# A change to a kernel

A Trainium2 kernel in Tile. Each change is traced through the code before it is run; then its result is given, and at the end why.

## The kernel

This version passes the check below. Parts that the changes do not touch are left out, as marked.

~~~python
import math
from contextlib import ExitStack, contextmanager
import numpy as np
import concourse.bass as bass
import concourse.tile as tile
from concourse import mybir
from concourse._compat import with_exitstack
F32 = mybir.dt.float32
BF16 = mybir.dt.bfloat16
I32 = mybir.dt.int32
AF = mybir.ActivationFunctionType
ALU = mybir.AluOpType
AX = mybir.AxisListType
PSUM = bass.MemoryType.PSUM
P = 128
S = 64
C = 4
B = 8
GT = C * P
NEG = -1.0e30
MAGIC = 12582912.0
E = 8
_CONST = {}
def _constants():
    p = np.arange(P)
    parts = []
    def put(name, a):
        a = np.asarray(a, np.float32)
        at = sum(x.shape[1] for x in parts)
        _CONST[name] = slice(at, at + a.shape[1])
        parts.append(a)
    put("ident", np.eye(P))
    put("causal", np.where(np.arange(S)[None, :] <= (p % S)[:, None], 0.0, NEG))
    head = p // 8
    qgroup = (head >> 3) * 2 + ((head >> 1) & 1)
    kgroup = ((head >> 2) & 1) * 2 + (head & 1)
    put("mq", (qgroup[:, None] == np.arange(4)[None, :]) / math.sqrt(8.0))
    put("mk", kgroup[:, None] == np.arange(4)[None, :])
    put("parity", (p // S)[:, None] == (np.arange(16) & 1)[None, :])
    put("iota", np.broadcast_to(np.arange(S), (P, S)))
    put("rel", np.broadcast_to(np.arange(5), (P, 5)))
    put("rank", np.broadcast_to(E - np.arange(E), (P, E)))
    put("nhalf", np.full((P, C), -0.5))
    put("ones", np.ones((P, P)))
    return np.concatenate(parts, axis=1).astype(np.float32)
_CONSTANTS = _constants()
@with_exitstack
def tile_decoder(ctx: ExitStack, tc: tile.TileContext, w: dict, const: bass.AP, out: bass.AP, layers: int = 3):
    nc = tc.nc
    V, A, G, T = nc.vector, nc.scalar, nc.gpsimd, nc.tensor
    n_seq = w["x"].shape[0]
    NG = n_seq // B
    NC = NG * C
    assert n_seq % B == 0 and NC <= P
    cpool = ctx.enter_context(tc.tile_pool(name="cpool", bufs=1))
    small = ctx.enter_context(tc.tile_pool(name="small", bufs=3))
    psum = ctx.enter_context(tc.tile_pool(name="psum", bufs=1, space=PSUM))
    dram = ctx.enter_context(tc.tile_pool(name="dram", bufs=1, space=bass.MemoryType.DRAM))
    BANKS = {"a": 3, "b": 3, "c": 2}
    PIPELINE = {"u": 2, "fT": 6, "qm": 3, "km": 2, "sco": 5, "pT": 2, "o": 2, "sel": 2, "r2": 2, "r2T": 2, "ctxT": 5}
    BUFS = {}
    counter = [0]
    pools = {}
    @contextmanager
    def layer_pools(name, side, bufs=2):
        with ExitStack() as scope:
            mp = scope.enter_context(tc.tile_pool(name=f"{name}_w", bufs=1, side=side))
            pools["work"] = scope.enter_context(tc.tile_pool(name=f"{name}_t", bufs=bufs, side=side))
            yield mp
    def bank(tag, dtype=F32):
        counter[0] += 1
        return psum.tile([P, 512], dtype, tag=tag, bufs=BANKS[tag], name=f"ps{tag}{counter[0]}")
    def mm(o, lhsT, rhs, start=True, stop=True):
        T.matmul(o, lhsT=lhsT, rhs=rhs, start=start, stop=stop)
    def evac(i, o, src):
        if i % 2:
            A.copy(o, src)
        else:
            V.tensor_copy(o, src)
    def sm(shape, name, bufs=None):
        counter[0] += 1
        return small.tile(shape, F32, tag=name, name=f"{name}_{counter[0]}", bufs=bufs)
    def wk(shape, name, dtype=F32, bufs=None):
        counter[0] += 1
        return pools["work"].tile(shape, dtype, tag=name, name=f"{name}_{counter[0]}", bufs=bufs)
    xf = w["x"].rearrange("b s d -> (b s) d")
    of = out.rearrange("b s d -> (b s) d")
    cf = w["ctx_1024"].rearrange("b s d -> (b s) d")
    def tokens(ap, g):
        return ap[g * GT : (g + 1) * GT, :].rearrange("(c p) d -> p c d", p=P)
    cst = cpool.tile([P, const.shape[1]], F32, tag="cst", name="cst")
    nc.sync.dma_start(cst, const)
    k = {name: cst[:, at] for name, at in _CONST.items()}
    ident = k["ident"]
    identb = cpool.tile([P, P], BF16, tag="identb", name="identb")
    V.tensor_copy(identb, ident)
    xs = []
    for g in range(NG):
        xg = cpool.tile([P, C, P], F32, tag=f"x{g}", name=f"x{g}")
        nc.sync.dma_start(xg, tokens(xf, g))
        xs.append(xg)
    ctxT = [None] * NG
    rows = [
        ("norm1_w", w["L0_attn_norm1_w"]),
        ("norm2_w", w["L0_attn_norm2_w"]),
        ("gate_w", w["L0_attn_norm_gate_w"]),
        ("conv_b", w["L0_attn_conv_b"][0:256]),
        ("mlp_b1", w["L0_attn_mlp_b1"]),
        ("qkv_b", w["L1_attn_Wqkv_b"]),
        ("conv1_b", w["L1_attn_conv_b"]),
        ("moe_b1", w["L1_ffn_b1"].rearrange("e h -> (e h)")),
    ]
    n_rows = sum(v.shape[0] // P for _, v in rows)
    vrow = cpool.tile([n_rows, P], F32, tag="vrow", name="vrow")
    vec = {}
    at = 0
    vcol = cpool.tile([P, n_rows], F32, tag="vcol", name="vcol")
    for name, v in rows:
        r = v.shape[0] // P
        nc.sync.dma_start(vrow[at : at + r, :], v.rearrange("(r p) -> r p", p=P))
        vec[name] = vcol[:, at : at + r]
        at += r
    pv = bank("a")
    T.transpose(pv[:, :n_rows], vrow, ident[:n_rows, :n_rows])
    V.tensor_copy(vcol, pv[:, :n_rows])
    def broadcast(pool, name, ap, n):
        t = pool.tile([P, n], F32, tag=f"bc_{name}", name=f"bc_{name}")
        nc.sync.dma_start(t, ap.partition_broadcast(P))
        return t
    def load(name, shape, ap, pool):
        t = pool.tile(shape, F32, tag=name, name=name)
        nc.sync.dma_start(t, ap)
        return t
    def rsqrt(o, src, mul, eps):
        t = sm([P, C], "rsq")
        G.tensor_scalar(t, src, mul, eps, ALU.mult, ALU.add)
        G.tensor_tensor(o, t, k["nhalf"], ALU.pow)
    def moments(X):
        mv = sm([P, C, 2], "mv")
        st = sm([P, C, 6], "st")
        for c in range(C):
            V.bn_stats(st[:, c, :], X[:, c, :])
            V.bn_aggr(mv[:, c, :], st[:, c, :])
        return mv
    def layernorm(X):
        mv = moments(X)
        rstd = sm([P, C], "rstd")
        rsqrt(rstd, mv[:, :, 1], 1.0, 1e-5)
        u = wk([P, C, P], "u", bufs=BUFS.get("u"))
        for c in range(C):
            V.tensor_scalar(u[:, c, :], X[:, c, :], mv[:, c, 0:1], rstd[:, c : c + 1], ALU.subtract, ALU.mult)
        return u
    def transposed(X, name, i=0, tag="a"):
        pt = bank(tag)
        for c in range(C):
            T.transpose(pt[:, c * P : (c + 1) * P], X[:, c, :], ident)
        o = wk([P, GT], name, bufs=BUFS.get(name))
        evac(i, o, pt)
        return o
    def weight_T(o, src, n, i=0):
        pt = bank("a")
        for r in range(n):
            T.transpose(pt[:, r * P : (r + 1) * P], src[:, r, :], ident)
        evac(i, o, pt[:, : n * P].rearrange("p (r d) -> p r d", d=P))
    def mamba():
        with layer_pools("mamba", "left") as mp:
            def mt(shape, name):
                return mp.tile(shape, F32, tag=name, name=name)
# ... lines 169 to 177 left out
            for i in range(2):
                rows, of = slice(32 * i, 32 * i + 16), slice(256 + 16 * i, 272 + 16 * i)
                V.tensor_copy(wbc[:, rows], win[:, 512 + 16 * i : 528 + 16 * i])
                nc.sync.dma_start(tbc[rows, :], w["L0_attn_conv_w"][of, :])
                nc.sync.dma_start(bcb[rows, :], w["L0_attn_conv_b"][of].unsqueeze(1))
            wout = load("wout", [P, 2, P], w["L0_attn_W_out"].rearrange("(b p) d -> p b d", p=P), mp)
            for b in range(2):
# ... lines 185 to 198 left out
            steps = dram.tile([NC * 4, P], F32, tag="steps", name="steps")
            hT, mvs, r1s = [], [], []
            dt = mt([P, NC, 4], "dt")
            for g in range(NG):
                X = xs[g]
# ... lines 204 to 216 left out
                for c in range(C):
                    V.tensor_scalar(h[:, c, :], X[:, c, :], mv[:, c, 0:1], rs[:, c : c + 1], ALU.subtract, ALU.mult)
                pt = bank("a")
                for c in range(C):
                    T.transpose(pt[:, c * P : (c + 1) * P], h[:, c, :], ident)
                ht = mt([P, GT], f"hT{g}")
                A.copy(ht, pt)
# ... lines 224 to 226 left out
                V.tensor_tensor(
                    dt[:, g * C : (g + 1) * C, :],
                    pd[:, : C * 4].rearrange("p (c h) -> p c h", h=4),
                    dtb.unsqueeze(1).to_broadcast([P, C, 4]),
                    ALU.add,
                )
                hT.append(ht)
                mvs.append(mv)
                r1s.append(r1)
            e1 = mt([P, NC, 4], "e1")
            A.activation(e1, dt, AF.Abs)
            A.activation(e1, e1, AF.Exp, scale=-1.0)
            nega = mt([P, 4], "nega")
            A.activation(nega, alog, AF.Exp)
            V.tensor_scalar(nega, nega, -1.0, None, ALU.mult)
            wp = mt([P, NC, 4], "wp")
# ... lines 243 to 246 left out
            V.tensor_scalar(fix, wp, -1.0, None, ALU.add)
            V.tensor_tensor(fix, e1, fix, ALU.subtract)
            V.reciprocal(wp, wp)
            V.tensor_tensor(fix, fix, wp, ALU.mult)
            V.tensor_tensor(lw, lw, fix, ALU.add)
            V.tensor_scalar(dt, dt, 0.0, None, ALU.max)
            V.tensor_tensor(dt, dt, lw, ALU.add)
            a = mt([P, NC, 4], "a")
            V.tensor_tensor(a, dt, nega.unsqueeze(1).to_broadcast([P, NC, 4]), ALU.mult)
            V.tensor_copy(eye4, ident.unsqueeze(1).to_broadcast([P, 4, P]))
            A.activation(a, a, AF.Exp)
            per = P // 4
            for n0 in range(0, NC, per):
                m = min(per, NC - n0)
                pt = bank("a")
                T.transpose(pt[: m * 4, 0:P], a[:, n0 : n0 + m, :].rearrange("p n h -> p (n h)"), ident)
                rows = wk([P, P], "arows")
                V.tensor_copy(rows[: m * 4], pt[: m * 4, 0:P])
                V.memset(rows[: m * 4].rearrange("p (b s) -> p b s", s=S)[:, :, 0:1], 0.0)
                nc.sync.dma_start(steps[n0 * 4 : (n0 + m) * 4, :], rows[: m * 4])
            def conv(o, y, raw, n, tap, bias):
                r3 = raw.rearrange("p (b s) -> p b s", s=S)
                y3 = y.rearrange("p (b s) -> p b s", s=S)
                A.activation(y[:n], raw[:n], AF.Identity, scale=tap[:, 2:3], bias=bias)
                for t, d in ((1, 1), (0, 2)):
                    V.scalar_tensor_tensor(
                        y3[:n, :, d:S], r3[:n, :, 0 : S - d], tap[:, t : t + 1], y3[:n, :, d:S], ALU.mult, ALU.add
                    )
                for p0, p1, at in o:
                    A.activation(at, y[p0:p1], AF.Silu)
            def project(g):
# ... lines 278 to 295 left out
                for b in range(2):
                    pz = bank("a")
                    mm(pz, win[:, b * P : (b + 1) * P], hT[g])
                    A.activation(zs[:, b, :], pz, AF.Silu)
                return da, xc, bT, cT, zs
            def recur(g, da, xc, bT, cT, zs):
                pys = [bank("c") for _ in range(2)]
# ... lines 303 to 353 left out
                X = xs[g]
# ... lines 355 to 372 left out
            def mlp(g, v):
                vT = transposed(v, "vT", 1, "b")
                hid = wk([P, 4, GT], "hid")
                for b in range(4):
                    ph = bank("a")
                    mm(ph, w1[:, b * P : (b + 1) * P], vT)
                    A.activation(hid[:, b, :], ph, AF.Silu, bias=vec["mlp_b1"][:, b : b + 1])
                po = bank("b")
                for c in range(C):
                    for b in range(4):
                        mm(po[:, c * P : (c + 1) * P], hid[:, b, c * P : (c + 1) * P], w2[:, b, :], b == 0, b == 3)
                V.tensor_tensor(xs[g], xs[g], po.rearrange("p (c d) -> p c d", c=C), ALU.add)
# ... lines 385 to 390 left out
    def pointers(mp):
        def nat(key):
            t = wk([P, P], "natw", bufs=2)
            nc.sync.dma_start(t, w[f"L0_xattn_{key}"])
            return t
# ... lines 396 to 405 left out
        woT = mp.tile([P, 1, P], F32, tag="woT", name="woT")
        weight_T(woT, nat("Wout").unsqueeze(1), 1)
        wqk = mp.tile([P, 2, P], F32, tag="wqk", name="wqk")
        wvo = mp.tile([P, 2, P], F32, tag="wvo", name="wvo")
# ... lines 410 to 415 left out
        pi = mp.tile([NC, P], I32, tag="pi", name="pi")
        nc.sync.dma_start(pi, w["itok_BxS_0_4092"].rearrange("(c b) s -> c (b s)", b=2))
        pf = mp.tile([NC, P], F32, tag="pf", name="pf")
# ... lines 419 to 421 left out
        idx = mp.tile([P, 3, NC], F32, tag="idx", name="idx")
# ... lines 423 to 426 left out
        def group(g):
# ... lines 428 to 459 left out
            for n in range(3):
                V.tensor_tensor(
                    hot[:, n],
                    k["iota"].unsqueeze(1).to_broadcast([P, C, S]),
                    idx[:, n, g * C : (g + 1) * C].unsqueeze(2).to_broadcast([P, C, S]),
                    ALU.is_equal,
                )
            rid = sm([P, C], "rid")
            pick = wk([P, C, S], "pick")
            V.tensor_tensor(pick, idg, hot[:, 0], ALU.mult)
            V.tensor_reduce(rid, pick, AX.X, ALU.add)
            yield
            uT = transposed(layernorm(xs[g]), "fT", 1)
            yield
            psc = bank("c")
            for b in range(B):
                mm(
                    psc[(b % 2) * S : (b % 2) * S + S, (b // 2) * P : (b // 2) * P + P],
                    uT[:, b * S : (b + 1) * S],
                    kT[:, b].rearrange("p i s -> p (i s)"),
                )
            s3 = sm([P, 3, 2, C], "s3")
            sc4 = psc.rearrange("p (c i s) -> p c i s", c=C, i=2)
            for n in range(3):
                sel = wk([P, 2, C, S], "sel", bufs=BUFS["sel"])
                V.tensor_tensor(
                    sel,
                    sc4.rearrange("p c i s -> p i c s"),
                    hot[:, n].unsqueeze(1).to_broadcast([P, 2, C, S]),
                    ALU.mult,
                )
                V.tensor_reduce(s3[:, n], sel, AX.X, ALU.add)
            yield
            rel, v1, v2 = (s3[:, n, 0, :] for n in range(3))
            cand = sm([P, 6, C], "cand")
            msk = sm([P, 6, C], "msk")
            dif = sm([P, C], "dif")
            V.tensor_tensor(cand[:, 0], v1, v2, ALU.add)
            V.tensor_tensor(cand[:, 1], v1, v2, ALU.max)
            V.tensor_scalar(cand[:, 2], v1, -1.0, None, ALU.mult)
            V.tensor_tensor(cand[:, 3], cand[:, 2], v2, ALU.max)
            V.tensor_tensor(dif, v1, v2, ALU.subtract)
            V.scalar_tensor_tensor(cand[:, 4], dif, -1.0, dif, ALU.mult, ALU.max)
            V.tensor_copy(cand[:, 5], rel)
            V.tensor_tensor(
                msk[:, 0:5],
                rid.unsqueeze(1).to_broadcast([P, 5, C]),
                k["rel"].unsqueeze(2).to_broadcast([P, 5, C]),
                ALU.is_equal,
            )
            V.tensor_reduce(msk[:, 5], msk[:, 0:5].rearrange("p r c -> p c r"), AX.X, ALU.add)
            V.tensor_scalar(msk[:, 5], msk[:, 5], -1.0, 1.0, ALU.mult, ALU.add)
            V.tensor_tensor(cand, cand, msk, ALU.mult)
            V.tensor_reduce(s3[:, 0, 0, :], cand.rearrange("p r c -> p c r"), AX.X, ALU.add)
            yield
            by = s3.rearrange("p n i c -> p (i c) n")
            m3 = sm([P, 2 * C], "m3")
            V.tensor_reduce(m3, by, AX.X, ALU.max)
            s3f = s3.rearrange("p n i c -> p n (i c)")
            V.tensor_tensor(s3f, s3f, m3.unsqueeze(1).to_broadcast([P, 3, 2 * C]), ALU.subtract)
            A.activation(s3f, s3f, AF.Exp)
            V.tensor_reduce(m3, by, AX.X, ALU.add)
            V.reciprocal(m3, m3)
            V.tensor_tensor(s3f, s3f, m3.unsqueeze(1).to_broadcast([P, 3, 2 * C]), ALU.mult)
            yield
            att = wk([P, C, 2, S], "att")
            tmp = [att, wk([P, C, 2, S], "att1"), wk([P, C, 2, S], "att2")]
            for i in range(2):
                for n in range(3):
                    (G if n == 1 else V).tensor_tensor(
                        tmp[n][:, :, i, :],
                        hot[:, n],
                        s3[:, n, i, :].unsqueeze(2).to_broadcast([P, C, S]),
                        ALU.mult,
                    )
            G.tensor_tensor(att, att, tmp[1], ALU.add)
            G.tensor_tensor(att, att, tmp[2], ALU.add)
            yield
            aT = transposed(att.rearrange("p c i s -> p c (i s)"), "fT", 1, "b")
            po = bank("c")
            for b in range(B):
# ... lines 541 to 545 left out
            V.tensor_tensor(xs[g], xs[g], po.rearrange("p (c d) -> p c d", c=C), ALU.add)
        return group
    def ternary(mp):
        b1 = broadcast(mp, "ffn_b1", w["L0_ffn_b1"], 512)
        b2 = broadcast(mp, "ffn_b2", w["L0_ffn_b2"], P)
        def ternary_weight(name, nat):
            tot = sm([P, 1], "wtot")
            V.tensor_reduce(tot, nat, AX.XY, ALU.add, apply_absolute_value=True)
            pw = bank("a")
            mm(pw[:, 0:1], k["ones"], tot)
            ws = mp.tile([P, 1], F32, tag=f"ws{name}", name=f"ws{name}")
            V.tensor_scalar(ws, pw[:, 0:1], 1.0 / 65536.0, 1e-5, ALU.mult, ALU.max)
            rw = sm([P, 1], "rw")
            V.reciprocal(rw, ws)
            V.tensor_scalar(nat, nat, rw, MAGIC, ALU.mult, ALU.add)
            V.tensor_scalar(nat, nat, -MAGIC, 1.0, ALU.add, ALU.min)
            q = wk([P, 4, P], "r", BF16)
            V.tensor_scalar(q, nat, -1.0, None, ALU.max)
            pt = bank("b", BF16)
            for r in range(4):
                T.transpose(pt[:, r * P : (r + 1) * P], q[:, r, :], identb)
            qT = mp.tile([P, 4, P], BF16, tag=f"qT{name}", name=f"qT{name}")
            V.tensor_copy(qT, pt.rearrange("p (r d) -> p r d", d=P))
            V.tensor_scalar(ws, ws, 1.0 / 127.0, None, ALU.mult)
            return qT, ws
        def natural(ap):
            t = wk([P, 4, P], "sco", bufs=BUFS["sco"])
            nc.sync.dma_start(t, ap)
            return t
        q1, ws1 = ternary_weight("1", natural(w["L0_ffn_W1"].rearrange("(b p) d -> p b d", p=P)))
        q2, ws2 = ternary_weight("2", natural(w["L0_ffn_W2"].rearrange("d (b h) -> d b h", b=4)))
        def scales(mx, ws):
            V.tensor_scalar(mx, mx, 1e-5, None, ALU.max)
            inv = sm([P, C], "inv")
            V.reciprocal(inv, mx)
            V.tensor_scalar(inv, inv, 127.0, None, ALU.mult)
            back = sm([P, C], "back")
            V.tensor_scalar(back, mx, ws, None, ALU.mult)
            return inv, back
        def group(g):
            u = layernorm(xs[g])
            yield
            mx = sm([P, C], "mx")
            V.tensor_reduce(mx, u, AX.X, ALU.max, apply_absolute_value=True)
            inv, back = scales(mx, ws1)
            for c in range(C):
                V.tensor_scalar(u[:, c, :], u[:, c, :], inv[:, c : c + 1], MAGIC, ALU.mult, ALU.add)
# ... lines 593 to 598 left out
            A.copy(rT, pt)
            yield
            h = wk([P, C, 512], "h")
            for c in range(C):
# ... lines 603 to 605 left out
                if c % 2:
                    yield
            A.activation(h, h, AF.Gelu)
            yield
            mx2 = sm([P, C], "mx")
            V.tensor_reduce(mx2, h, AX.X, ALU.max, apply_absolute_value=True)
            inv2, back2 = scales(mx2, ws2)
            G.tensor_tensor(xs[g], xs[g], b2.unsqueeze(1).to_broadcast([P, C, P]), ALU.add)
            po = bank("c")
            for c in range(C):
                V.tensor_scalar(h[:, c, :], h[:, c, :], inv2[:, c : c + 1], MAGIC, ALU.mult, ALU.add)
                r2 = wk([P, 512], "r2", BF16, bufs=BUFS["r2"])
                V.tensor_scalar(r2, h[:, c, :], -MAGIC, None, ALU.add)
                pt = bank("b", BF16)
                for b in range(4):
                    T.transpose(pt[:, b * P : (b + 1) * P], r2[:, b * P : (b + 1) * P], identb)
                r2T = wk([P, 512], "r2T", BF16, bufs=BUFS["r2T"])
                A.copy(r2T, pt)
                for b in range(4):
                    mm(po[:, c * P : (c + 1) * P], r2T[:, b * P : (b + 1) * P], q2[:, b, :], b == 0, b == 3)
                yield
            for c in range(C):
                V.scalar_tensor_tensor(
                    xs[g][:, c, :],
                    po[:, c * P : (c + 1) * P],
                    back2[:, c : c + 1],
                    xs[g][:, c, :],
                    ALU.mult,
                    ALU.add,
                )
        return group
    def spread(o, src, scale, bias, engines):
        s3 = src.rearrange("p (b s) -> p b s", s=S)
        for i in range(4):
            if engines[i] == "a":
                A.activation(
                    o[:, :, i, :],
                    s3,
                    AF.Identity,
                    scale=scale[:, i : i + 1],
                    bias=0.0 if bias is None else bias[:, i : i + 1],
                )
            elif bias is None:
                V.tensor_scalar(o[:, :, i, :], s3, scale[:, i : i + 1], None, ALU.mult)
            else:
                V.tensor_scalar(o[:, :, i, :], s3, scale[:, i : i + 1], bias[:, i : i + 1], ALU.mult, ALU.add)
    def values(v9, srcT, wv):
        for half in range(2):
            pvv = bank("a")
            for j in range(4):
                b = half * 4 + j
                for i in range(2):
                    mm(pvv[i * S : (i + 1) * S, j * P : (j + 1) * P], srcT[:, b * S : (b + 1) * S], wv)
            V.tensor_tensor(
                v9[:, half * 4 : half * 4 + 4, :, 0:8],
                pvv.rearrange("p (b h d) -> p b h d", b=4, h=16),
                k["parity"].unsqueeze(1).unsqueeze(3).to_broadcast([P, 4, 16, 8]),
                ALU.mult,
            )
    def attend(qm, km, v9, mask):
        o = wk([P, C, 16, 8], "o", bufs=BUFS["o"])
        def weights(b):
            psc = bank("b")
            for gg in range(2):
                mm(
                    psc[:, gg * 256 : (gg + 1) * 256],
                    qm[:, b, 2 * gg : 2 * gg + 2, :].rearrange("p g q -> p (g q)"),
                    km[:, b].rearrange("p j s -> p (j s)"),
                )
            sco = wk([P, 8, S], "sco", bufs=BUFS["sco"])
            V.tensor_tensor(
                sco,
                psc.rearrange("p (h s) -> p h s", s=S),
                mask(b).unsqueeze(1).to_broadcast([P, 8, S]),
                ALU.add,
            )
            mx = sm([P, 8], "amx", bufs=6)
            V.tensor_reduce(mx, sco, AX.X, ALU.max)
            G.tensor_tensor(sco, sco, mx.unsqueeze(2).to_broadcast([P, 8, S]), ALU.subtract)
            A.activation(sco, sco, AF.Exp)
            return sco
        def means(b, sco, pav):
            ppt = bank("a")
            for i in range(4):
                T.transpose(
                    ppt[:, i * P : (i + 1) * P],
                    sco[:, 2 * i : 2 * i + 2, :].rearrange("p j s -> p (j s)"),
                    ident,
                )
            pT = wk([P, 512], "pT", bufs=BUFS["pT"])
            A.copy(pT, ppt)
            half = b % 2
            for i in range(4):
                for g2 in range(2):
                    n = i * 2 + g2
                    mm(
                        pav[half * S : (half + 1) * S, n * 18 : (n + 1) * 18],
                        pT[:, i * P + g2 * S : i * P + (g2 + 1) * S],
                        v9[:, b, 2 * n : 2 * n + 2, :].rearrange("p h d -> p (h d)"),
                    )
        ahead = 2
        ready = [weights(b) for b in range(ahead)]
        yield
        for b in range(B):
            if b + ahead < B:
                ready.append(weights(b + ahead))
            if b % 2 == 0:
                pav = bank("c")
            means(b, ready[b], pav)
            if b % 2:
                av = pav[:, 0:144].rearrange("p (h d) -> p h d", d=9)
                rs = sm([P, 16], "ars")
                V.reciprocal(rs, av[:, :, 8])
                V.tensor_tensor(
                    o[:, b // 2], av[:, :, 0:8], rs.unsqueeze(2).to_broadcast([P, 16, 8]), ALU.mult
                )
            yield
        return o.rearrange("p c h d -> p c (h d)")
    def value_tiles(mp, name, n):
        tiles = []
        for i in range(n):
            v9 = mp.tile([P, B, 16, 9], F32, tag=f"v9_{name}{i}", name=f"v9_{name}{i}")
            V.tensor_copy(v9[:, :, :, 8], k["parity"].unsqueeze(1).to_broadcast([P, B, 16]))
            tiles.append(v9)
        return tiles
    def causal(mp):
        def natural(shape, ap):
            t = wk(shape, "sco", bufs=BUFS["sco"])
            nc.sync.dma_start(t, ap)
            return t
        nat = natural([P, 3, P], w["L1_attn_Wqkv_w"].rearrange("(r p) d -> p r d", p=P))
        wqkv = mp.tile([P, 3, P], F32, tag="wqkv", name="wqkv")
        weight_T(wqkv, nat, 3)
        nat = natural([P, P, 3], w["L1_attn_conv_w"])
        wconv = mp.tile([P, 3, P], F32, tag="wconv", name="wconv")
        natk = wk([P, 3, P], "sco", bufs=BUFS["sco"])
        V.tensor_copy(natk, nat.rearrange("p i t -> p t i"))
        weight_T(wconv, natk, 3, 1)
        nat = natural([P, P], w["L1_attn_out_w"])
        wo = mp.tile([P, 1, P], F32, tag="wo", name="wo")
        weight_T(wo, nat.unsqueeze(1), 1)
        ob = broadcast(mp, "out_b", w["L1_attn_out_b"], P)
        bias = mp.tile([P, 3, 4], F32, tag="bias", name="bias")
        V.tensor_scalar(bias[:, 0], k["mq"], vec["qkv_b"][:, 0:1], None, ALU.mult)
        V.tensor_scalar(bias[:, 1], k["mk"], vec["qkv_b"][:, 1:2], None, ALU.mult)
        V.tensor_scalar(bias[:, 2], k["mq"], vec["conv1_b"][:, 0:1], None, ALU.mult)
        v9s = value_tiles(mp, "a", 2)
        def group(g):
            uT = transposed(layernorm(xs[g]), "fT", 1)
            yield
            G.tensor_tensor(xs[g], xs[g], ob.unsqueeze(1).to_broadcast([P, C, P]), ALU.add)
            qm = wk([P, B, 4, S], "qm", bufs=BUFS["qm"])
            pq = bank("a")
            mm(pq, wqkv[:, 0, :], uT)
            spread(qm, pq, k["mq"], bias[:, 0], "aavv")
            yield
            km = wk([P, B, 4, S], "km", bufs=BUFS["km"])
            pk = bank("a")
            mm(pk, wqkv[:, 1, :], uT)
            spread(km, pk, k["mk"], bias[:, 1], "aavv")
            yield
            v9 = v9s[g % 2]
            values(v9, uT, wqkv[:, 2, :])
            yield
            def context(q):
                o = yield from attend(q, km, v9, lambda b: k["causal"])
                pt = bank("a")
                for c in range(C):
                    T.transpose(pt[:, c * P : (c + 1) * P], o[:, c, :], ident)
                oT = wk([P, GT], "fT", bufs=BUFS["fT"])
                V.tensor_scalar(oT, pt, vec["qkv_b"][:, 2:3], None, ALU.add)
                return oT
            oT = yield from context(qm)
            pq2 = bank("a")
            i3 = oT.rearrange("p (b s) -> p b s", s=S)
            o3 = pq2.rearrange("p (b s) -> p b s", s=S)
            mm(pq2, wconv[:, 1, :], oT, True, False)
            mm(o3[:, :, 1:S], wconv[:, 0, :], i3[:, :, 0 : S - 1], False, False)
            mm(o3[:, :, 0 : S - 1], wconv[:, 2, :], i3[:, :, 1:S], False, True)
            qm2 = wk([P, B, 4, S], "qm", bufs=BUFS["qm"])
            spread(qm2, pq2, k["mq"], bias[:, 2], "aavv")
            yield
            oT2 = yield from context(qm2)
            po = bank("a")
            for c in range(C):
                mm(po[:, c * P : (c + 1) * P], oT2[:, c * P : (c + 1) * P], wo[:, 0, :])
            V.tensor_tensor(xs[g], xs[g], po.rearrange("p (c d) -> p c d", c=C), ALU.add)
        return group
    def cross(mp):
        wq = load("x_wq", [P, P], w["L1_xattn_wq"].rearrange("h n d -> h (n d)"), mp)
        wkk = load("x_wk", [P, P], w["L1_xattn_wk"].rearrange("h n d -> h (n d)"), mp)
        wv = load("x_wv", [P, P], w["L1_xattn_wv"].rearrange("h n d -> h (n d)"), mp)
        wo = load("x_wo", [P, P], w["L1_xattn_wo"].rearrange("n d h -> (n d) h"), mp)
        v9s = value_tiles(mp, "x", 1)
        def group(g):
            mask = wk([P, B, S], "mask")
            for i in range(2):
                nc.sync.dma_start(
                    mask[i * S : (i + 1) * S],
                    w["mask_Bx1xSxS2_ff0"][g * B : (g + 1) * B].rearrange("b o q s -> q (b o) s"),
                )
            uT = transposed(layernorm(xs[g]), "fT", 1)
            yield
            qm = wk([P, B, 4, S], "qm", bufs=BUFS["qm"])
            pq = bank("a")
            mm(pq, wq, uT)
            spread(qm, pq, k["mq"], None, "aavv")
            yield
            km = wk([P, B, 4, S], "km", bufs=BUFS["km"])
            pk = bank("a")
            mm(pk, wkk, ctxT[g])
            spread(km, pk, k["mk"], None, "aavv")
            yield
            v9 = v9s[0]
            values(v9, ctxT[g], wv)
            yield
            o = yield from attend(qm, km, v9, lambda b: mask[:, b, :])
            oT = transposed(o, "fT")
            po = bank("a")
            for c in range(C):
                mm(po[:, c * P : (c + 1) * P], oT[:, c * P : (c + 1) * P], wo)
            V.tensor_tensor(xs[g], xs[g], po.rearrange("p (c d) -> p c d", c=C), ALU.add)
        return group
    def pipeline():
        BUFS.update(PIPELINE)
        with layer_pools("mid", "left", 1) as mp:
            stages = [stage(mp) for stage in (pointers, ternary, causal, cross)]
            pieces = (8, 9, 24, 13)
            for t in range(NG + len(stages) - 1):
                running = []
                for i, stage in enumerate(stages):
                    if 0 <= t - i < NG:
                        running.append([0, i, stage(t - i)])
                while running:
                    n = min(range(len(running)), key=lambda j: (running[j][0] + 0.5) / pieces[running[j][1]])
                    running[n][0] += 1
                    if next(running[n][2], running) is running:
                        running.pop(n)
        BUFS.clear()
    def experts():
        with layer_pools("moe", "right") as mp:
            gw = load("gate_W", [P, E], w["L1_ffn_gate_W"], mp)
            w1 = load("moe_w1", [P, E, 256], w["L1_ffn_W1"].rearrange("e d h -> d e h"), mp)
            w2 = load("moe_w2", [P, E, 2, P], w["L1_ffn_W2"].rearrange("e (b p) d -> p e b d", p=P), mp)
            b2 = load("moe_b2", [E, P], w["L1_ffn_b2"], mp)
            def over(ap):
                return ap.unsqueeze(2).to_broadcast([P, C, E])
            for g in range(NG):
                X = xs[g]
# ... lines 855 to 861 left out
                m = sm([P, 3, C], "gm")
                V.tensor_reduce(m[:, 0], lg, AX.X, ALU.max)
                V.tensor_tensor(gates, lg, over(m[:, 0]), ALU.subtract)
                A.activation(gates, gates, AF.Exp)
                V.tensor_reduce(m[:, 0], gates, AX.X, ALU.add)
                V.reciprocal(m[:, 0], m[:, 0])
                V.tensor_tensor(gates, gates, over(m[:, 0]), ALU.mult)
                one = sm([P, 2, C, E], "one")
                top = sm([P, C], "top")
                for n in range(2):
                    V.tensor_reduce(m[:, n], gates, AX.X, ALU.max)
                    V.tensor_tensor(one[:, n], gates, over(m[:, n]), ALU.is_equal)
                    V.tensor_tensor(one[:, n], one[:, n], k["rank"].unsqueeze(1).to_broadcast([P, C, E]), ALU.mult)
                    V.tensor_reduce(top, one[:, n], AX.X, ALU.max)
                    V.tensor_tensor(one[:, n], one[:, n], over(top), ALU.is_equal)
                    if n == 0:
# ... lines 878 to 894 left out
                for c in range(C):
                    T.transpose(pt[:E, c * P : (c + 1) * P], cw[:, c, :], ident)
                cT = wk([E, GT], "cwT")
                V.tensor_copy(cT, pt[:E, :])
# ... lines 899 to 902 left out
                for e in range(E):
                    hid = wk([P, 2, GT], "ehid", bufs=3)
                    for b in range(2):
                        ph = bank("a")
                        mm(ph, w1[:, e, b * P : (b + 1) * P], uT)
                        A.activation(hid[:, b, :], ph, AF.Relu, bias=vec["moe_b1"][:, 2 * e + b : 2 * e + b + 1])
                    po = bank("c")
                    for c in range(C):
# ... lines 911 to 931 left out
def kernel(**inputs):
    import concourse.bacc as bacc
    from concourse.bass_utils import run_bass_kernel_spmd
    nc = bacc.Bacc("TRN2", target_bir_lowering=False, num_devices=1)
    arrays, w = {}, {}
    for name, a in inputs.items():
        a = np.ascontiguousarray(a)
        a = a.reshape(1) if a.ndim == 0 else a
        arrays[f"in_{name}"] = a
        w[name] = nc.dram_tensor(f"in_{name}", a.shape, mybir.dt.from_np(a.dtype), kind="ExternalInput").ap()
    arrays["in_constants"] = _CONSTANTS
    const = nc.dram_tensor("in_constants", _CONSTANTS.shape, F32, kind="ExternalInput").ap()
    out = nc.dram_tensor("out_0", inputs["x"].shape, F32, kind="ExternalOutput").ap()
    with tile.TileContext(nc) as tc:
        tile_decoder(tc, w, const, out)
    r = run_bass_kernel_spmd(nc, [arrays], core_ids=[0])
    return r.results[0]["out_0"]
~~~

## The check

Each version is built for the chip and then run in the instruction-level simulator with its race detector on. The run must end, and the outputs must be finite and agree with the reference within bounds. A version can fail by a data race, a semaphore race, a deadlock, NaN or inf, wrong values, a read of memory that it has not written, or a refusal by the build. The simulator fills memory that was never written with NaN and refuses most reads of bytes that still belong to an earlier tile. Tile gives a tile its slot at its first write; tiles of one tag take their slots in the order in which the code first writes them, while other ready work may be reordered; a deadlock over slots is found when the kernel is built.

## Change 1, to the kernel above

~~~diff
--- before.py
+++ after.py
@@ -32,10 +32,8 @@
     put("ident", np.eye(P))
     put("causal", np.where(np.arange(S)[None, :] <= (p % S)[:, None], 0.0, NEG))
     head = p // 8
-    qgroup = (head >> 3) * 2 + ((head >> 1) & 1)
-    kgroup = ((head >> 2) & 1) * 2 + (head & 1)
-    put("mq", (qgroup[:, None] == np.arange(4)[None, :]) / math.sqrt(8.0))
-    put("mk", kgroup[:, None] == np.arange(4)[None, :])
+    put("mq", (((head >> 1) & 1)[:, None] == np.arange(2)[None, :]) / math.sqrt(8.0))
+    put("mk", (head & 1)[:, None] == np.arange(2)[None, :])
     put("parity", (p // S)[:, None] == (np.arange(16) & 1)[None, :])
     put("iota", np.broadcast_to(np.arange(S), (P, S)))
     put("rel", np.broadcast_to(np.arange(5), (P, 5)))
@@ -56,8 +54,8 @@
     small = ctx.enter_context(tc.tile_pool(name="small", bufs=3))
     psum = ctx.enter_context(tc.tile_pool(name="psum", bufs=1, space=PSUM))
     dram = ctx.enter_context(tc.tile_pool(name="dram", bufs=1, space=bass.MemoryType.DRAM))
-    BANKS = {"a": 3, "b": 3, "c": 2}
-    PIPELINE = {"u": 2, "fT": 6, "qm": 3, "km": 2, "sco": 5, "pT": 2, "o": 2, "sel": 2, "r2": 2, "r2T": 2, "ctxT": 5}
+    BANKS = {"a": 2, "b": 4, "c": 2}
+    PIPELINE = {"u": 2, "fT": 6, "qm": 3, "km": 2, "sco": 10, "pT": 2, "o": 2, "sel": 2, "r2": 2, "r2T": 2, "ctxT": 5}
     BUFS = {}
     counter = [0]
     pools = {}
@@ -636,7 +634,7 @@
         return group
     def spread(o, src, scale, bias, engines):
         s3 = src.rearrange("p (b s) -> p b s", s=S)
-        for i in range(4):
+        for i in range(len(engines)):
             if engines[i] == "a":
                 A.activation(
                     o[:, :, i, :],
@@ -664,32 +662,41 @@
             )
     def attend(qm, km, v9, mask):
         o = wk([P, C, 16, 8], "o", bufs=BUFS["o"])
-        def weights(b):
-            psc = bank("b")
-            for gg in range(2):
-                mm(
-                    psc[:, gg * 256 : (gg + 1) * 256],
-                    qm[:, b, 2 * gg : 2 * gg + 2, :].rearrange("p g q -> p (g q)"),
-                    km[:, b].rearrange("p j s -> p (j s)"),
-                )
-            sco = wk([P, 8, S], "sco", bufs=BUFS["sco"])
-            V.tensor_tensor(
-                sco,
-                psc.rearrange("p (h s) -> p h s", s=S),
-                mask(b).unsqueeze(1).to_broadcast([P, 8, S]),
-                ALU.add,
-            )
-            mx = sm([P, 8], "amx", bufs=6)
-            V.tensor_reduce(mx, sco, AX.X, ALU.max)
-            G.tensor_tensor(sco, sco, mx.unsqueeze(2).to_broadcast([P, 8, S]), ALU.subtract)
-            A.activation(sco, sco, AF.Exp)
-            return sco
-        def means(b, sco, pav):
+        def weights(quad):
+            banks = [bank("b") for _ in range(4)]
+            for j in range(4):
+                b = 4 * quad + j
+                for r in range(4):
+                    rows = slice(r * 32, r * 32 + 32)
+                    mm(
+                        banks[r][:, j * P : (j + 1) * P],
+                        qm[rows, b].rearrange("p g q -> p (g q)"),
+                        km[rows, b].rearrange("p j s -> p (j s)"),
+                    )
+            scos = []
+            for r in range(4):
+                sco = wk([P, 4, 2, S], "sco", bufs=BUFS["sco"])
+                V.tensor_tensor(
+                    sco,
+                    banks[r].rearrange("p (b h s) -> p b h s", b=4, s=S),
+                    mask(4 * quad).unsqueeze(2).to_broadcast([P, 4, 2, S]),
+                    ALU.add,
+                )
+                scos.append(sco)
+            for sco in scos:
+                mx = sm([P, 8], "amx", bufs=6)
+                s3 = sco.rearrange("p b h s -> p (b h) s")
+                V.tensor_reduce(mx, s3, AX.X, ALU.max)
+                G.tensor_tensor(s3, s3, mx.unsqueeze(2).to_broadcast([P, 8, S]), ALU.subtract)
+                A.activation(sco, sco, AF.Exp)
+                yield
+            return scos
+        def means(b, scos, pav):
             ppt = bank("a")
-            for i in range(4):
+            for r in range(4):
                 T.transpose(
-                    ppt[:, i * P : (i + 1) * P],
-                    sco[:, 2 * i : 2 * i + 2, :].rearrange("p j s -> p (j s)"),
+                    ppt[:, r * P : (r + 1) * P],
+                    scos[r][:, b % 4].rearrange("p j s -> p (j s)"),
                     ident,
                 )
             pT = wk([P, 512], "pT", bufs=BUFS["pT"])
@@ -703,15 +710,15 @@
                         pT[:, i * P + g2 * S : i * P + (g2 + 1) * S],
                         v9[:, b, 2 * n : 2 * n + 2, :].rearrange("p h d -> p (h d)"),
                     )
-        ahead = 2
-        ready = [weights(b) for b in range(ahead)]
-        yield
+        ready = yield from weights(0)
         for b in range(B):
-            if b + ahead < B:
-                ready.append(weights(b + ahead))
+            if b % 4 == 0:
+                scos = ready
+            if b == 1:
+                ready = yield from weights(1)
             if b % 2 == 0:
                 pav = bank("c")
-            means(b, ready[b], pav)
+            means(b, scos, pav)
             if b % 2:
                 av = pav[:, 0:144].rearrange("p (h d) -> p h d", d=9)
                 rs = sm([P, 16], "ars")
@@ -745,7 +752,7 @@
         wo = mp.tile([P, 1, P], F32, tag="wo", name="wo")
         weight_T(wo, nat.unsqueeze(1), 1)
         ob = broadcast(mp, "out_b", w["L1_attn_out_b"], P)
-        bias = mp.tile([P, 3, 4], F32, tag="bias", name="bias")
+        bias = mp.tile([P, 3, 2], F32, tag="bias", name="bias")
         V.tensor_scalar(bias[:, 0], k["mq"], vec["qkv_b"][:, 0:1], None, ALU.mult)
         V.tensor_scalar(bias[:, 1], k["mk"], vec["qkv_b"][:, 1:2], None, ALU.mult)
         V.tensor_scalar(bias[:, 2], k["mq"], vec["conv1_b"][:, 0:1], None, ALU.mult)
@@ -754,21 +761,21 @@
             uT = transposed(layernorm(xs[g]), "fT", 1)
             yield
             G.tensor_tensor(xs[g], xs[g], ob.unsqueeze(1).to_broadcast([P, C, P]), ALU.add)
-            qm = wk([P, B, 4, S], "qm", bufs=BUFS["qm"])
+            qm = wk([P, B, 2, S], "qm", bufs=BUFS["qm"])
             pq = bank("a")
             mm(pq, wqkv[:, 0, :], uT)
-            spread(qm, pq, k["mq"], bias[:, 0], "aavv")
-            yield
-            km = wk([P, B, 4, S], "km", bufs=BUFS["km"])
+            spread(qm, pq, k["mq"], bias[:, 0], "av")
+            yield
+            km = wk([P, B, 2, S], "km", bufs=BUFS["km"])
             pk = bank("a")
             mm(pk, wqkv[:, 1, :], uT)
-            spread(km, pk, k["mk"], bias[:, 1], "aavv")
+            spread(km, pk, k["mk"], bias[:, 1], "av")
             yield
             v9 = v9s[g % 2]
             values(v9, uT, wqkv[:, 2, :])
             yield
             def context(q):
-                o = yield from attend(q, km, v9, lambda b: k["causal"])
+                o = yield from attend(q, km, v9, lambda b: k["causal"].unsqueeze(1).to_broadcast([P, 4, S]))
                 pt = bank("a")
                 for c in range(C):
                     T.transpose(pt[:, c * P : (c + 1) * P], o[:, c, :], ident)
@@ -782,8 +789,8 @@
             mm(pq2, wconv[:, 1, :], oT, True, False)
             mm(o3[:, :, 1:S], wconv[:, 0, :], i3[:, :, 0 : S - 1], False, False)
             mm(o3[:, :, 0 : S - 1], wconv[:, 2, :], i3[:, :, 1:S], False, True)
-            qm2 = wk([P, B, 4, S], "qm", bufs=BUFS["qm"])
-            spread(qm2, pq2, k["mq"], bias[:, 2], "aavv")
+            qm2 = wk([P, B, 2, S], "qm", bufs=BUFS["qm"])
+            spread(qm2, pq2, k["mq"], bias[:, 2], "av")
             yield
             oT2 = yield from context(qm2)
             po = bank("a")
@@ -806,20 +813,20 @@
                 )
             uT = transposed(layernorm(xs[g]), "fT", 1)
             yield
-            qm = wk([P, B, 4, S], "qm", bufs=BUFS["qm"])
+            qm = wk([P, B, 2, S], "qm", bufs=BUFS["qm"])
             pq = bank("a")
             mm(pq, wq, uT)
-            spread(qm, pq, k["mq"], None, "aavv")
-            yield
-            km = wk([P, B, 4, S], "km", bufs=BUFS["km"])
+            spread(qm, pq, k["mq"], None, "av")
+            yield
+            km = wk([P, B, 2, S], "km", bufs=BUFS["km"])
             pk = bank("a")
             mm(pk, wkk, ctxT[g])
-            spread(km, pk, k["mk"], None, "aavv")
+            spread(km, pk, k["mk"], None, "av")
             yield
             v9 = v9s[0]
             values(v9, ctxT[g], wv)
             yield
-            o = yield from attend(qm, km, v9, lambda b: mask[:, b, :])
+            o = yield from attend(qm, km, v9, lambda b: mask[:, b : b + 4, :])
             oT = transposed(o, "fT")
             po = bank("a")
             for c in range(C):
@@ -830,7 +837,7 @@
         BUFS.update(PIPELINE)
         with layer_pools("mid", "left", 1) as mp:
             stages = [stage(mp) for stage in (pointers, ternary, causal, cross)]
-            pieces = (8, 9, 24, 13)
+            pieces = (8, 9, 38, 20)
             for t in range(NG + len(stages) - 1):
                 running = []
                 for i, stage in enumerate(stages):
~~~

### Trace

1. Hunks in order.
   - `_constants`: `mq` and `mk` shrink from 4 columns to 2.
   - `BANKS`: tag a 3→2, b 3→4, c stays 2, total 8. `PIPELINE["sco"]`: 5→10.
   - `spread`: the loop runs over `len(engines)`.
   - `weights`: a generator over quads of sequences. It takes four `b` banks, runs K=32 matmuls from partition rows `r*32`, writes four `sco` tiles, and yields four times.
   - `means`: transposes `scos[r][:, b % 4]`.
   - Loop in `attend`: quad 1 is requested at `b == 1`.
   - `bias`, `qm`, `km`: 2 groups instead of 4. `mask(...)` now returns four sequences.
   - `pieces`: (8, 9, 38, 20).

2. Does the head arithmetic survive? Rows `32r..32r+31` hold heads 4r to 4r+3. The q column is `(head >> 1) & 1` and the k column is `head & 1`. So `banks[r]` holds head 4r+2g+j at partition half g and column j. `means` puts `scos[r]` at `ppt` block r, and `n = i * 2 + g2` with `v9[:, b, 2 * n : 2 * n + 2, :]` names heads 4i+2·g2+{0,1}. The two agree. For quad 1, `banks[r]` column block j is sequence 4+j, and `b % 4` recovers j.

3. Are the row tiles legal, and can they collide? The operands start at partitions 0, 32, 64 and 96. The Trainium skill's TensorE page lists exactly these as tile positions. Its PSUM page warns of two different row tiles writing one bank; here row tile r writes only `banks[r]`, and each of the four is its own tile. Each matmul has start=True and covers its own 128 columns once, so clearing has_written bits loses no sum. No fault here.

4. Shapes and space. `k["causal"]` becomes [P,4,S], then [P,4,2,S]; `mask[:, b : b + 4, :]` matches at b = 0 and 4. `spread` with "av" fills both groups. `bias[:, 0]` is [P,2], matching `mq`. Per partition, `qm` drops from 3×8 to 3×4 KiB and `km` from 2×8 to 2×4 KiB, while `sco` grows by 5×2 KiB: a net reduction.

5. Is `sco` deep enough? Within one `attend`, quad 1's four tiles are first written in the piece that begins `b == 1`, while quad 0 is still needed by `means(1)` to `means(3)`. That is 8 live tiles per `attend`. Causal and cross share the tag, so demand can exceed 10. Whether reordering rescues this needs the piece order.

6. Piece order, from `(running[j][0] + 0.5) / pieces[...]`. An `attend` takes 16 yields: four for quad 0, `means(0)`, four for quad 1, and seven more `means`.
   - Causal pieces: first attend quad 0 (C0) at piece 5, 4.5/38=.118; quad 1 (C1) at piece 10, .250; `means(1..3)` at .355, .382, .408; `means(7)` at .513. Second attend quad 0 (D0) at piece 22, 21.5/38=.566; its `means(0)` at piece 26, 25.5/38=.671.
   - Cross pieces: quad 0 (X0) at piece 5, .225; `means(0)` at .425; quad 1 (X1) at piece 10, .475; `means(1)` at piece 14, 13.5/20=.675; `means(2)` at .725; `means(3)` at .775.
   - `sco` first-write order is therefore C0, X0, C1, X1, D0.

7. First trip, C1 at .250. C0 and X0 hold 8 slots; C1[0] and C1[1] take the last two, and C1[2] must wait for C0. C0 is freed by causal `means(1..3)`, later in the code. Do these depend on anything stuck? They read C0 and need `a`, `pT` and `c` in order. Cross `means(0)`, at .425, comes after them in `a` and `pT`. No `sco`-dependent tile precedes them in those tags. They can be hoisted, so C0 frees and C1 completes. This shortage resolves.

8. Middle trip, X1 at .475. X0 and C1 hold 8. X1[0] and X1[1] take two; X1[2] and X1[3] wait for C1, freed by causal `means(4..7)` at .434 to .513. Cross `means(1)` is behind these in `a` and `pT`, so they proceed. X1 completes; X0 and X1 hold 8 and two slots are free.

9. Next, D0 at .566. D0[0] and D0[1] take the two free slots; D0[2] needs one of X0 or X1. X1 is freed later still, through cross `means(4..7)`. X0 is freed only when cross has transposed it in `means(1)`, `means(2)` and `means(3)`. What precedes those in their tags?
   - In `a`, `ppt = bank("a")` of causal `means(0)` (.671) precedes the `ppt` of cross `means(1)` (.675).
   - In `pT`, causal's `pT` likewise precedes cross's.

10. Following the slots. Causal `ppt` may be first written from `scos[0]` = D0[0], taking one of the two `a` banks. Its third transpose reads D0[2], which has no slot, so `A.copy(pT, ppt)` cannot run and the bank stays held. Cross `means(1)` may take the second `a` bank and finish its transposes, but its own `A.copy(pT, ppt)` is a first write of a `pT` tile, and must follow causal's first write of `pT`. Both `a` banks are now held. Cross `means(2)` needs a third, so `means(2)` and `means(3)` never read X0.
    The cycle: D0[2] waits for X0's slot; X0 waits for cross `means(2)`; that waits for an `a` bank; that waits for cross's `pT`, behind causal's `pT`; that waits for D0[2].

11. Could another order escape? D0 cannot get more than two free slots: ten slots, less X0 and X1, which both precede D0's first writes. If causal `ppt` took its bank later, cross `ppt` would wait behind it by tag order, which is no better. The `b` banks of D0 rows 2 and 3 also stay held, adding pressure only. The old version kept two tiles per `attend` between pieces and a third inside one piece, so 2+3 = 5 matched its depth.

12. When is the situation met? `if 0 <= t - i < NG` runs cross on group 0 beside causal on group 1 at t=3, if NG is at least 2. The batch size is not printed, but `v9s[g % 2]` with two value tiles fits several groups. The order in step 6 depends only on these two stages' ratios, so the other stages cannot alter it.

13. Remaining places. Tag `a` at two banks in `project`, `recur` and `experts` rests partly on left-out lines and is not guessed at. `amx` at six is read and dropped in order; X1's tiles precede D0's blocked ones or wait only on D0. `c` at two carries `pav` and the ternary `po`; that contention is secondary to step 10.

14. Weighing. The arithmetic, operand placement, banks and shapes hold. The slot cycle among `sco`, `a` and `pT` follows from the code order on every schedule that respects first-write order, and is met while the schedule is built, before any value exists. The forecast is a deadlock found by the build; the residual doubt is the unprinted group count.

Verdict before the run: it deadlocks (chance of passing: 12 in 100).

### Result

The version deadlocked.

~~~text
DeadlockException: Deadlock detected!
Tile cg_1729_7403 (needed by I-7404, InstDMACopy from kernel.py::427) is waiting for a slot of tag 'cg' of pool 'mid_t' (bufs=1); all of that tag's slots are held by cg_1478_6305.
Tile mask_1714_7349 (needed by I-7350, InstDMACopy from kernel.py::810) is waiting for a slot of tag 'mask' of pool 'mid_t' (bufs=1); all of that tag's slots are held by mask_1463_6251.
Tile sco_1359_5751 (needed by I-5752, InstTensorTensor from kernel.py::679) is waiting for a slot of tag 'sco' of pool 'mid_t' (bufs=10); all of that tag's slots are held by sco_1274_5405, sco_1275_5407, sco_1276_5409, sco_1277_5411, sco_1331_5642, sco_1332_5644, sco_1333_5646, sco_1334_5648, sco_1357_5747, sco_1358_5749.
Tile psb1385_5854 (needed by I-5858, InstMatmult from kernel.py::72) is waiting for a slot of tag 'b' of pool 'psum' (bufs=4); all of that tag's slots are held by psb1355_5729, psb1356_5730, psb1383_5852, psb1384_5853.
Tile r2_1438_6129 (needed by I-6130, InstTensorScalarPtr from kernel.py::616) is waiting for a slot of tag 'r2' of pool 'mid_t' (bufs=2); all of that tag's slots are held by r2_1392_5885, r2_1414_6002.
Tile psa1397_5903 (needed by I-5904, InstMatmult from kernel.py::697) is waiting for a slot of tag 'a' of pool 'psum' (bufs=2); all of that tag's slots are held by psa1375_5804, psa1377_5819.
Tile hot_1796_7664 (needed by I-7665, InstTensorTensor from kernel.py::459) is waiting for a slot of tag 'hot' of pool 'mid_t' (bufs=1); all of that tag's slots are held by hot_1545_6566.
Tile idg_2011_8627 (needed by I-8628, InstDMACopy from kernel.py::436) is waiting for a slot of tag 'idg' of pool 'mid_t' (bufs=1); all of that tag's slots are held by idg_1760_7529.
If the tiles on a line above must be live at the same time, raise bufs= for their tag or give some of them another tag.
  line 952, in kernel: with tile.TileContext(nc) as tc:
~~~

## Trying a fix

Steps 5 to 10 of the trace found this fault. The message's ten sco holders are X0, X1 and two tiles of D0; sco_1359 is D0[2], and psa1397 at line 697 is the blocked cross bank. A repair must bound live tiles: `if b == 1` requests quad 1 before quad 0 is finished.

~~~diff
--- before.py
+++ after.py
@@ -711,10 +711,7 @@
                         v9[:, b, 2 * n : 2 * n + 2, :].rearrange("p h d -> p (h d)"),
                     )
-        ready = yield from weights(0)
         for b in range(B):
             if b % 4 == 0:
-                scos = ready
-            if b == 1:
-                ready = yield from weights(1)
+                scos = yield from weights(b // 4)
             if b % 2 == 0:
                 pav = bank("c")
~~~

Each `attend` now keeps four sco tiles live in code order, so causal and cross need eight of ten, with no added memory. The 16 yields per attend and `pieces` stay as they were, and no `pav` is held across `weights`. Late in a trip causal and cross `pav` meet ternary's `po` over two c banks. Left-out uses of tags a and b, and values never yet checked, remain the risk. Chance of passing: 83 in 100.

The patched version passed the check.

The run confirms that drawing each quad at `b % 4 == 0` cures the deadlock, which the build finds; the patched version was then checked in the simulator, not on a chip. It gives up the change's early request of quad 1 in code order. "A repair must bound live tiles" is too strong: 16 `sco` slots would hold both attends' quads, but their fit in memory was not tried. The `c` bank risk did not stop this run, and no other place needed mending.

## Why change 1 failed

The rule that decides the case comes from the check's text: tiles of one tag are first written in code order. A waiting tile therefore holds back every later tile of its tag, even one whose work would free the slot.

Before the change, `ahead = 2` released one `sco` tile at each `means`, so no `attend` had to hold two whole quads while it asked for slots.

On a chip. The build stops while the instructions are being ordered, so no program exists and nothing reaches a chip.

The trace in hindsight. The forecast before the run was right. Steps 6, 9 and 10 decided it: the ratios .475, .566, .671, .675 and .725 recount, and the holders fit them. The result bears out steps 7 and 8, since the shortages they describe resolved and X1 has all four tiles. It also settles the doubt of step 12, which was inferred from `v9s[g % 2]`: there are at least two groups, though the exact count is not printed. The side remark of step 11 on the `b` banks is borne out by `psb1355` and `psb1356`. The trace left out causal's next quad, likely `psb1383` to `psb1385`, and the ternary `r2` stall behind it. Step 13 left tag `a` in the left-out lines open; the patched version passed with two `a` banks.

To carry over. When a software pipeline widens its lookahead and two interleaved stages share a tag, list the first writes of that tag in emitted order and check that the reads releasing the oldest tiles need no bank or slot that is queued behind the tile that waits, queued behind a tile whose first write depends on it, or held by work that needs it.
